# A change to a kernel

A Trainium2 kernel in raw Bass for eight cores. Each change is traced through the code before it is run; then its result is given, and at the end why.

## The inputs

From the reference program:

~~~python
kernel_name = 'mk_prb_d1_jaxref_1024_3d6b6d'
def setup_inputs(seed: int = 0):
    np.random.seed(seed)
    _w = jnp.asarray
    def _L0_attn_setup():
        import jax, jax.numpy as jnp
        import numpy as np
        D_K = 128
        key = jax.random.key(seed)
        ks = jax.random.split(key, 5)
        B, T, D = (4, 2048, 1024)
        scale = 0.02
        return {'x': jax.random.normal(ks[0], (B, T, D), dtype=jnp.float32), 'Wq': jax.random.normal(ks[1], (D, D_K), dtype=jnp.float32) * scale, 'Wk': jax.random.normal(ks[2], (D, D_K), dtype=jnp.float32) * scale, 'Wv': jax.random.normal(ks[3], (D, D_K), dtype=jnp.float32) * scale, 'Wo': jax.random.normal(ks[4], (D_K, D), dtype=jnp.float32) * scale}
    _L0_attn_in = _L0_attn_setup()
    def _L0_ffn_setup():
        import jax, jax.numpy as jnp
        import numpy as np
        B, S, D_MODEL, D_FF = (4, 2048, 1024, 4096)
        def _quantum_transform(hidden, theta, w_real, w_imag):
            imag = w_imag * jnp.sin(theta + hidden * 0.1)
            quantum_phase = jnp.cos(theta) * w_real + jnp.sin(theta) * w_imag
            return hidden + quantum_phase * imag * 0.1
        key = jax.random.key(seed)
        ks = jax.random.split(key, 8)
        return {'x': jax.random.normal(ks[0], (B, S, D_MODEL), dtype=jnp.float32), 'W1': jax.random.normal(ks[1], (D_MODEL, D_FF), dtype=jnp.float32) * (1.0 / np.sqrt(D_MODEL)), 'b1': jnp.zeros((D_FF,), dtype=jnp.float32), 'quantum_phases': jax.random.normal(ks[2], (D_FF,), dtype=jnp.float32) * (2.0 * np.pi), 'quantum_weights_real': jax.random.normal(ks[3], (D_FF,), dtype=jnp.float32) * 0.1, 'quantum_weights_imag': jax.random.normal(ks[4], (D_FF,), dtype=jnp.float32) * 0.1, 'W2': jax.random.normal(ks[5], (D_FF, D_MODEL), dtype=jnp.float32) * (1.0 / np.sqrt(D_FF)), 'b2': jnp.zeros((D_MODEL,), dtype=jnp.float32)}
    _L0_ffn_in = _L0_ffn_setup()
    _d = {
        "L0_attn_x": _L0_attn_in["x"],
        "L0_attn_Wq": _L0_attn_in["Wq"],
        "L0_attn_Wk": _L0_attn_in["Wk"],
        "L0_attn_Wv": _L0_attn_in["Wv"],
        "L0_attn_Wo": _L0_attn_in["Wo"],
        "L0_ffn_W1": _L0_ffn_in["W1"],
        "L0_ffn_b1": _L0_ffn_in["b1"],
        "L0_ffn_quantum_phases": _L0_ffn_in["quantum_phases"],
        "L0_ffn_quantum_weights_real": _L0_ffn_in["quantum_weights_real"],
        "L0_ffn_quantum_weights_imag": _L0_ffn_in["quantum_weights_imag"],
        "L0_ffn_W2": _L0_ffn_in["W2"],
        "L0_ffn_b2": _L0_ffn_in["b2"],
    }
    _x0 = _d["L0_attn_x"]
    _d["L0_attn_x"] = jax.random.normal(jax.random.fold_in(jax.random.key(seed), 1), (16, 2048, 1024), dtype=_x0.dtype)
    del _x0
    return _d
~~~

## The kernel

This version passes the check below. Parts that the changes do not touch are left out, as marked.

~~~python
import math
import numpy as np
import ml_dtypes
from contextlib import ExitStack
import concourse.bass as bass
import concourse.mybir as mybir
from concourse.bass_utils import run_bass_kernel_spmd
F32 = mybir.dt.float32
BF16 = mybir.dt.bfloat16
AF = mybir.ActivationFunctionType
ALU = mybir.AluOpType
AX = mybir.AxisListType
NCORE = 8
T = 2048
D = 1024
DK = 128
DFF = 4096
NSEQ = 2
NTOK = NSEQ * T
NCD = D // 128
NCF = DFF // 128
GT = 256
NG = NTOK // GT
GPS = T // GT
QSCALE = float(DK) ** -0.5
LNEPS = 1e-5
LAG = 5
NRB = 12
XBAR = 4
WARM = 140
VMASK = 6
RELU_ACT = 16
HEAD = 4
G0 = 3
NS = NG - G0
HALF = NCF // 2
S0 = G0 * NCF
RING = 8
SRING = 7
ZRING = 20
WRING = 4
TAIL = 13
LEAD = 12.0
RATE = 3.1
NWIDE = 8
PIECES = (1,) * 20 + (2,) * 6
NPIECE = len(PIECES)
FIRST = [sum(PIECES[:p]) for p in range(NPIECE)]
PIECE_OF = [p for p in range(NPIECE) for _ in range(PIECES[p])]
MAGIC = 1.5 * 2.0 ** 23
PI_HI = 3.140625
PI_LO = math.pi - PI_HI
UNITS = [(0, c) for c in range(HEAD)]
# ... lines 54 to 58 left out
def pair_at(k, i):
    return i if k % 2 == 0 else HALF - 1 - i
UNITS += [(g, pair_at(g - G0, i) + HALF * half) for g in range(G0, NG)
          for i in range(HALF) for half in range(2)]
NU = len(UNITS)
UNIT_OF = {gc: u for u, gc in enumerate(UNITS)}
FIRST_UNIT = {g: min(UNIT_OF[g, c] for c in range(NCF)) for g in range(NG)}
LAST_UNIT = {g: max(UNIT_OF[g, c] for c in range(NCF)) for g in range(NG)}
PASSES = [(g, a, b) for a, b in ((0, 6), (6, 12), (12, 18), (18, 25), (25, 32))
          for g in range(2)]
PASSES += [(g, 0, NCF) for g in range(2, G0)]
TURNS = [(UNIT_OF[g, c], c == a, c == b - 1, b == NCF)
         for g, a, b in PASSES for c in range(a, b)]
NT = len(TURNS)
QK_AT = {20: 0, 28: 1, 37: 2}
QK_AT.update({32 * (g - 1) + 3: g for g in range(XBAR - 1, NG)})
VV_AT = {slot + 1: g for slot, g in QK_AT.items()}
LOGITS_AT, PROBS_T_AT, MOVE_AT, EXP_AT, PV_AT = {}, {}, {}, {}, {}
LOAD_AT, STATS_AT, NORM_AT, TRANS_AT, RES_LOAD_AT, B2_AT, WO_AT = {}, {}, {}, {}, {}, {}, {}
LAGS = {}
def n_keys(J):
    return (J % 16 + 1) * 128
def n_seg(J):
    return (J % 16) // 4 + 1
def seg_w(J, si):
    return min(n_keys(J) - si * 512, 512)
def usual_lag(slot):
    return 9 if slot < 62 else LAG
# ... lines 87 to 126 left out
def second_turns():
    pass_end = [n for n in range(NT) if TURNS[n][2]]
    end_of = [min(e for e in pass_end if e >= n) for n in range(NT)]
    at, nxt = {}, 0
    for slot in range(S0 + 8):
        lag = LAGS.get(slot, LAG)
        while nxt < NT and slot - nxt >= lag:
            end = end_of[nxt]
            ns = [nxt] if nxt < end - 2 else list(range(nxt, end + 1))
            if len(ns) > 1 and slot < end + min(3, lag):
                break
            assert all(TURNS[n][0] < slot for n in ns)
            at.setdefault(slot, []).append(ns)
            nxt = ns[-1] + 1
    assert nxt == NT
    return at
TURNS_AT = second_turns()
PASS_START = [sum(b - a for _, a, b in PASSES[:p]) for p in range(11)]
WO_AFTER = {PASS_START[6] + 2: 0, PASS_START[7] + 2: 1}
# ... lines 146 to 149 left out
    for slot in sorted(TURNS_AT):
# ... lines 151 to 160 left out
TURN_DONE, BANK_DONE, EVICTED = count_turns()
EVICTS = len(EVICTED)
TURN_CALL = {n: ns[-1] for slot in TURNS_AT for ns in TURNS_AT[slot] for n in ns}
PASS_OF_TURN = [p for p, (g, a, b) in enumerate(PASSES) for _ in range(a, b)]
PASS_LAST = [sum(b - a for _, a, b in PASSES[:p + 1]) - 1 for p in range(len(PASSES))]
def ring_of_acts():
    free, buf, given = [(i, None) for i in range(NRB)], {}, {}
    for slot in range(S0 + 8):
        done = {HEAD - 1: range(0, HEAD - 1)}.get(slot, range(slot - 1, slot))
        for u in done:
            if 0 <= u < S0 and slot >= HEAD - 1:
                buf[u], given[u] = free.pop(0)
        for ns in TURNS_AT.get(slot, []):
            for n in ns:
                free.append((buf[TURNS[n][0]], ns[-1]))
    return buf, given
RB_OF, RB_GIVEN = ring_of_acts()
def on_act(u):
    return u >= S0 or (4 <= u < RELU_ACT and u % 2 == 0)
ACT_RELUS = [u for u in range(NU) if on_act(u)]
DVE_RELUS = [u for u in range(NU) if not on_act(u)]
RELU_NO = {u: i + 1 for us in (ACT_RELUS, DVE_RELUS) for i, u in enumerate(us)}
def products(k):
    ends = range(TAIL, HALF)
    order = [(m, i) for i in (0, 1) for m in (1, 2, 5)] + [(m, i) for i in (0, 1) for m in (3, 4)]
    order += [(m, i) for i in range(2, TAIL) for m in (1, 2, 5, 3, 4)]
    order += [(m, i) for m in (3, 4) for i in ends]
    order += [(m, i) for m in (2, 5) for i in (*ends, "o")] + [(1, i) for i in ends]
    n = len(order)
    order += [(m, i) for i in range(12) for m in (6, 7)]
# ... lines 191 to 193 left out
    for j, (m, i) in enumerate(order):
        at = LEAD + (j / RATE if j < n else slow + (j - n) * fast)
        yield S0 + 32 * k + int(at), m, i
PRODUCTS_AT = {}
for _k in range(NS):
    for _slot, _m, _i in products(_k):
        PRODUCTS_AT.setdefault(_slot, []).append((_k, _m, _i))
CHAINS = (3, 4, 2, 5, 1, 6, 7)
CHAIN_LAST = {3: HALF - 1, 4: HALF - 1, 2: "o", 5: "o", 1: HALF - 1, 6: "o", 7: "o"}
OUT_ORDER = {3: ((0, 1, 1),), 4: ((1, 0, 1),), 2: ((1, 1, -1), (1, 0, 1)),
             5: ((0, 0, -1), (0, 1, 1)), 1: ((1, 1, 1), (0, 0, 1)),
             6: ((1, 1, 1),), 7: ((0, 0, 1),)}
NOUT = 10
OUTS = [(m, tt, h, sign) for m in CHAINS for tt, h, sign in OUT_ORDER[m]]
LAST_OUT = {(tt, h): max(j for j, o in enumerate(OUTS) if o[1:3] == (tt, h))
            for tt in range(2) for h in range(2)}
LAST_SLOT = max(PRODUCTS_AT) + 1
def count_ring():
    seen, at = [0] * WRING, {}
    for k in range(NS):
        for i in range(HALF):
            j = pair_at(k, i) % WRING
            if k == 0 or i >= WRING:
                seen[j] += 2 if j == 3 else 1
            at[HALF * k + i] = seen[j]
    return at
RING_LOADS = count_ring()
BUILD = 66
def tiles_in_memory():
    free, ln, res = [], {4: (4, None)}, {}
    for slot in range(LAST_SLOT):
        if slot in LOAD_AT:
            ln[LOAD_AT[slot]] = free.pop(0)
        if slot in NORM_AT and (slot < 60 or ln[NORM_AT[slot]][0] < 4):
            free.append((ln[NORM_AT[slot]][0], ("norm", NORM_AT[slot])))
        if slot in RES_LOAD_AT:
# ... lines 230 to 242 left out
LN_BUF, RES_BUF = tiles_in_memory()
RES_X = {t: t for t in range(4)}
RES_X.update({t: RES_BUF[t][0] for t in RES_BUF})
def numbered(keys):
    return {key: i + 1 for i, key in enumerate(keys)}
LOGITS_NO = numbered(LOGITS_AT[s] for s in sorted(LOGITS_AT))
PROBS_T_NO = numbered(key for s in sorted(PROBS_T_AT) for key in PROBS_T_AT[s])
def count_loads():
    n, ln, res = [1, 1, 1, 1, 0], {t: 1 for t in range(4)}, {}
    for slot in range(LAST_SLOT):
# ... lines 253 to 255 left out
        if slot in LOAD_AT:
# ... lines 257 to 259 left out
        if slot in RES_LOAD_AT:
# ... lines 261 to 264 left out
LN_LAND, RES_LAND = count_loads()
def count_stores():
    n, at = [0] * 5, {}
    for tile in range(2 * NG):
        n[RES_X[tile]] += 1
        at[tile] = n[RES_X[tile]]
    return at, n
STORE_NO, STORES = count_stores()
B2_NO = STORE_NO
def banks_of_attention():
    uses = [("tr", 0), ("tr", 1), ("tr", 2), ("tr", 3), ("unit", 6), ("unit", 7)]
    def attention(slot):
        if slot in QK_AT:
            uses.append(("qk", QK_AT[slot]))
        if slot in VV_AT:
            uses.append(("vv", VV_AT[slot]))
        if slot in LOGITS_AT:
            uses.append(("logits",) + LOGITS_AT[slot])
        for key in PROBS_T_AT.get(slot, []):
            uses.append(("probs_t",) + key)
        if slot in PV_AT:
            uses.append(("pv", PV_AT[slot]))
    alone = 0
    for slot in range(LAST_SLOT):
        if slot == S0:
            alone = len(uses)
        if slot < 64:
            attention(slot)
        if slot in TRANS_AT and TRANS_AT[slot] < 2 * XBAR:
# ... lines 294 to 296 left out
    bank, before, held = {}, {}, [None, None]
# ... lines 298 to 301 left out
A_BANK, A_BEFORE, A_LAST = banks_of_attention()
def build_nc():
    nc = bass.Bass("TRN2", target_bir_lowering=False)
    def dram(name, shape, dt=F32, kind="ExternalInput"):
        return nc.dram_tensor(name, shape, dt, kind=kind).ap()
# ... lines 307 to 317 left out
    with ExitStack() as ctx:
        def sbuf(name, shape, dt=F32):
            return ctx.enter_context(nc.sbuf_tensor(name, shape, dt))
        def psum(name, shape, dt=F32):
            return ctx.enter_context(nc.psum_tensor(name, shape, dt))
        def sem(name):
            return ctx.enter_context(nc.semaphore(name))
        W1_sb = sbuf("W1_sb", [128, NCD * DFF], BF16)
        W2_sb = sbuf("W2_sb", [128, NCF * D], BF16)
# ... lines 327 to 336 left out
        X = [sbuf(f"X{i}", [128, D]) for i in range(5)]
# ... lines 338 to 363 left out
        s_first = sem("s_first")
        s_second = sem("s_second")
        s_tr = sem("s_tr")
        s_qk = sem("s_qk")
# ... lines 368 to 372 left out
        s_sin = sem("s_sin")
        s_relu_act = sem("s_relu_act")
        s_relu_dve = sem("s_relu_dve")
        s_k = sem("s_k")
# ... lines 377 to 404 left out
        l_h = [sem(f"l_h{i}") for i in range(4)]
        l_o = [[sem(f"l_o{i}{h}") for h in range(2)] for i in range(5)]
        s_pairs = sem("s_pairs")
        s_zfree = sem("s_zfree")
        s_chain = sem("s_chain")
        s_sums = sem("s_sums")
        s_differ = sem("s_differ")
        s_build = sem("s_build")
        s_kept = {6: sem("s_kept6"), 7: sem("s_kept7")}
# ... lines 414 to 425 left out
        def bank_of_unit(u):
            return first_bank[u] if u < NWIDE else psW[u % 2]
        def sines_of_unit(u):
            return first_sines[u] if u < NWIDE else ss[u % 2][:]
        def unit_before(u):
            return u - NWIDE if u < NWIDE + 2 else u - 2
        def w1_block(c, k):
            p = PIECE_OF[c]
            at = FIRST[p] * D + (k * PIECES[p] + c - FIRST[p]) * 128
            return W1_sb[:, at:at + 128]
        def w2_cols(c, h):
            return W2_sb[:, c * D + h * 512:c * D + (h + 1) * 512]
        def kept(m, c):
            at = (c if m == 6 else HALF * 2 + c) * 512
            return W2_sb[:, at:at + 512]
        def acts_of(n):
            at = 8 * D + (n % RING) * 512
            return W2_sb[:, at:at + 512]
        def sums_of(n):
            at = 12 * D + (n % SRING) * 512
            return W2_sb[:, at:at + 512]
        WoS_sb = W2_sb[:, 12 * D + SRING * 512:16 * D]
        def differ_of(n):
            r = n % ZRING
            return X[3][:].bitcast(BF16)[:, r * 256:(r + 1) * 256] if r < 8 else rb[r - 8][:]
        stage = X[4][:].bitcast(BF16)
        def ring_block(c, b):
            j = c % WRING
            if j < 3:
                at = 24 * D + (j * 5 + b) * 512
            elif b < 4:
                return stage[:, b * 512:(b + 1) * 512]
            else:
                at = 24 * D + 15 * 512
            return W2_sb[:, at:at + 512]
        def pair_done(n):
            k, i = divmod(n, HALF)
            return (s_pairs, TAIL * k + i + 1) if i < TAIL else (s_chain, 7 * k + 5)
        def differ_done(n):
            k, i = divmod(n, HALF)
            return (s_zfree, 3 * k + i // 4 + 1) if i < 12 else (s_chain, 7 * k + 7)
        def acts_out(k, m):
            return s_chain, 7 * k + CHAINS.index(m) + 1
        def outs_before(k):
            return EVICTS + NOUT * k
        def xn_columns(tile):
            g, tt = divmod(tile, 2)
            return xn[g % 3][:].rearrange("p (k n) -> p k n", k=NCD)[
                :, :, tt * 128:(tt + 1) * 128]
        def normed(tile):
            return {1: pr[:, 0:D], 2: pr[:, D:2 * D],
                    3: lg[:, 1024:1536].bitcast(BF16)}.get(tile, xn_tm[:])
        def bank_emptied(key):
# ... lines 479 to 491 left out
            return s_o, key[1] + 1
        def tensor(e):
            def idle_work(n):
                for _ in range(n):
                    e.matmul(psO[3][:, 0:128], diag[:], diag[:], start=True, stop=True,
                             skip_group_check=True)
            def take_bank(*key):
                if A_BEFORE[key] is not None:
                    e.wait_ge(*bank_emptied(A_BEFORE[key]))
                return psA[A_BANK[key]]
            def transpose_tokens(tile):
                e.wait_ge(s_norm, tile + 1)
                if tile == 0:
                    e.wait_ge(l_idn, 16)
                ps = take_bank("tr", tile)[:].bitcast(BF16)
                tm = normed(tile)
                for k in range(NCD):
                    mm = e.transpose(ps[:, k * 128:(k + 1) * 128],
                                     tm[:, k * 128:(k + 1) * 128], idn_sb[:])
                mm.then_inc(s_tr, 1)
            def wait_tokens(g):
                if g == 0:
                    e.wait_ge(s_xn_act, 2)
                elif g == 1:
                    e.wait_ge(s_xn_act, 3)
                    e.wait_ge(s_xn_dve, 1)
                elif g < XBAR:
                    e.wait_ge(s_xn_dve, 2 * g - 1)
                else:
                    e.wait_ge(l_xt, 16 * (2 * (g - XBAR) + 2))
# ... lines 522 to 537 left out
            def queries_keys(g):
                wait_tokens(g)
                if g == 0:
                    e.wait_ge(l_wqkv, 16)
                ps = take_bank("qk", g)
                for col, w in ((0, Wq_sb), (GT, Wk_sb)):
                    for k in range(NCD):
                        mm = e.matmul(
                            ps[:, col:col + GT], w[:, k * DK:(k + 1) * DK],
                            xn[g % 3][:, k * GT:(k + 1) * GT], start=(k == 0),
                            stop=(k == NCD - 1), skip_group_check=True)
                mm.then_inc(s_qk, 1)
            def values(g):
                ps = take_bank("vv", g)
                for tt in range(2):
                    for k in range(NCD):
                        mm = e.matmul(
                            ps[:, tt * 128:(tt + 1) * 128],
                            xn[g % 3][:, k * GT + tt * 128:k * GT + (tt + 1) * 128],
                            Wv_sb[:, k * DK:(k + 1) * DK], start=(k == 0),
                            stop=(k == NCD - 1), skip_group_check=True)
                mm.then_inc(s_vv, 1)
# ... lines 560 to 576 left out
            def probs_t(J, si):
                w = seg_w(J, si)
                e.wait_ge(s_diag, J + 1)
                ps = take_bank("probs_t", J, si)
                for c in range(w // 128):
                    mm = e.matmul(
                        ps[:, c * 128:(c + 1) * 128],
                        pr[:, si * 512 + c * 128:si * 512 + (c + 1) * 128], diag[:],
                        start=True, stop=True, skip_group_check=True)
                mm.then_inc(s_prt, 1)
# ... lines 587 to 600 left out
            def attention(slot):
                if slot in QK_AT:
                    queries_keys(QK_AT[slot])
                if slot in VV_AT:
                    values(VV_AT[slot])
                if slot in LOGITS_AT:
                    logits(*LOGITS_AT[slot])
                for key in PROBS_T_AT.get(slot, []):
                    probs_t(*key)
                if slot in PV_AT:
                    weighted(PV_AT[slot])
            def attention_out(g):
                if g == 0:
                    e.wait_ge(l_wo, 16)
                e.wait_ge(s_o, 2 * g + 2)
                for i in range(4):
                    tt, h = divmod(i, 2)
                    mm = e.matmul(
                        psO[i][:], o_fm[g % 2][:, tt * 128:(tt + 1) * 128],
                        Wo_sb[:, h * 512:(h + 1) * 512], start=False, stop=False,
                        skip_group_check=True)
                mm.then_inc(s_wo, 1)
            def second(ns):
                us = [TURNS[n][0] for n in ns]
                begins, ends = TURNS[ns[0]][1], TURNS[ns[-1]][2]
                for u in us:
                    g, c = UNITS[u]
                    e.wait_ge(s_relu_act if on_act(u) else s_relu_dve, RELU_NO[u])
                    if g == 0 and c == FIRST[PIECE_OF[c]]:
                        e.wait_ge(l_w2[PIECE_OF[c]], 16)
                for i in range(4):
                    tt, h = divmod(i, 2)
                    if begins and ns[0] == 0:
                        e.wait_ge(s_u, 2 + i + 1)
                    elif begins:
                        e.wait_ge(s_evict, EVICTED[ns[0] - 1, i])
                    for u in us:
                        c = UNITS[u][1]
                        mm = e.matmul(
                            psO[i][:], rb[RB_OF[u]][:, tt * 128:(tt + 1) * 128],
                            W2_sb[:, c * D + h * 512:c * D + (h + 1) * 512],
                            start=begins and u == us[0], stop=ends and u == us[-1],
                            skip_group_check=True)
                    if ends or i == 3:
                        mm.then_inc(s_second, 1)
                if ns[-1] in WO_AFTER:
                    attention_out(WO_AFTER[ns[-1]])
            def product(k, m, i):
# ... lines 649 to 655 left out
                if m == 6 and i != "o":
                    e.wait_ge(s_differ, n + 1)
                if k == 0 and (m, i) == (6, 0):
                    e.wait_ge(s_kept[7], HALF)
                    e.wait_ge(s_wos, 1)
                if i == 0:
                    if m == 6:
                        e.wait_ge(s_evict, outs_before(k) + 1)
                    elif m == 7:
                        e.wait_ge(s_evict, outs_before(k) + 2)
                    elif k > 0:
                        done = {1: 8, 2: 4, 5: 6, 3: 9, 4: 10}[m]
                        e.wait_ge(s_evict, outs_before(k - 1) + done)
                    elif m == 4:
                        e.wait_ge(*bank_emptied(A_LAST))
                    else:
                        e.wait_ge(s_evict, EVICTS)
                if i == "o":
# ... lines 674 to 677 left out
                    rhs = WoS_sb if h == 2 else Wo_sb[:, h * 512:(h + 1) * 512]
                elif m >= 6:
                    lhs = differ_of(n)[:, (m - 6) * 128:(m - 5) * 128]
                    rhs = kept(m, c)
                else:
                    at = {1: 1, 2: 3, 5: 0, 3: 0, 4: 3}[m] * 128
                    lhs = (acts_of(n) if m in (3, 4) else sums_of(n))[:, at:at + 128]
                    rhs = ring_block(c, phase.index(m))
                mm = e.matmul(bank[:], lhs, rhs, start=(i == 0 and m < 6),
                              stop=(i == CHAIN_LAST[m]), skip_group_check=True)
                if i == CHAIN_LAST[m]:
                    mm.then_inc(s_chain, 1)
                elif m == 4 and i < TAIL:
                    mm.then_inc(s_pairs, 1)
                elif m == 7 and i in (3, 7, 11):
                    mm.then_inc(s_zfree, 1)
            e.wait_ge(s_ones, 1)
# ... lines 695 to 699 left out
            for slot in range(LAST_SLOT):
                if slot < NU:
                    first(slot)
                if slot == HEAD - 1:
# ... lines 704 to 713 left out
                if slot in WO_AT:
                    attention_out(WO_AT[slot])
                for ns in TURNS_AT.get(slot, []):
                    second(ns)
                for key in PRODUCTS_AT.get(slot, []):
                    product(*key)
        def vector(e):
            def statistics(tile, buf):
                i = tile % 2
                if tile < 4:
                    e.wait_ge(l_h[tile], 16)
                else:
                    e.wait_ge(l_x[buf], 16 * LN_LAND[tile])
                e.bn_stats(bn[i][:, 0:6], X[buf][:, 0:512])
                if tile < 4:
                    e.wait_ge(l_x[tile], 16)
                e.bn_stats(bn[i][:, 6:12], X[buf][:, 512:1024]).then_inc(s_stats, 1)
                e.wait_ge(s_stats, 2 * tile + 1)
                e.bn_aggr(mv[i][:], bn[i][:]).then_inc(s_stats, 1)
                e.wait_ge(s_stats, 2 * tile + 2)
                e.tensor_scalar(rs[i][:, 0:1], mv[i][:, 1:2], LNEPS, None,
                                ALU.add).then_inc(s_eps, 1)
            def normalise(tile, buf):
                i = tile % 2
                e.wait_ge(s_pow, tile + 1)
                if 4 <= tile <= 2 * XBAR:
                    e.wait_ge(s_tr, 1 if tile == 4 else tile)
                elif tile > 2 * XBAR:
                    e.wait_ge(l_xt, 16 * (tile - 2 * XBAR))
                e.tensor_scalar(normed(tile), X[buf][:], mv[i][:, 0:1], rs[i][:, 1:2],
                                ALU.subtract, ALU.mult).then_inc(s_norm, 1)
            def copy_tokens(tile):
                e.wait_ge(s_tr, tile + 1)
                if tile >= 6:
                    e.wait_ge(s_first, LAST_UNIT[tile // 2 - 3] + 1)
                src = psA[A_BANK["tr", tile]][:].bitcast(BF16).rearrange(
                    "p (k n) -> p k n", k=NCD)
                e.tensor_copy(xn_columns(tile), src).then_inc(s_xn_dve, 1)
            def relu(u):
                c = UNITS[u][1]
                e.wait_ge(s_u, u + 1)
                if RB_GIVEN[u] is not None:
                    e.wait_ge(s_second, TURN_DONE[RB_GIVEN[u]])
                e.tensor_scalar(rb[RB_OF[u]][:], u2[u % 2][:], b1c[:, c:c + 1], 0.0,
                                ALU.add, ALU.max).then_inc(s_relu_dve, 1)
            def hidden(u):
                c = UNITS[u][1]
                e.wait_ge(s_sin, u + 1)
                if u >= 2:
                    if on_act(u - 2):
                        e.wait_ge(s_relu_act, RELU_NO[u - 2])
                    elif u < RELU_ACT + 2 or u >= S0:
                        e.wait_ge(s_relu_dve, RELU_NO[u - 2])
                e.scalar_tensor_tensor(
                    u2[u % 2][:], sines_of_unit(u), Rp_sb[:, c:c + 1],
                    bank_of_unit(u)[:, 0:GT], ALU.mult, ALU.add).then_inc(s_u, 1)
            def unit(u):
                if u >= 1 and not on_act(u - 1):
                    relu(u - 1)
                hidden(u)
            def combine(n):
                u = S0 + 2 * n + 1
                acts = acts_of(n)
                ap = acts.ap
                e.wait_ge(s_relu_act, RELU_NO[u])
                if n >= SRING:
                    e.wait_ge(*pair_done(n - SRING))
                else:
                    e.wait_ge(s_kept[6], 12 + n // 2 + 1)
                row = ap[0]
                twice = bass.AP(acts.tensor, acts.offset, [list(row), [128, 2], [0, 2], [1, 128]])
                other = bass.AP(acts.tensor, acts.offset + 256,
                                [list(row), [0, 2], [128, 2], [1, 128]])
                e.tensor_tensor(sums_of(n).rearrange("p (a b c) -> p a b c", a=2, b=2), twice,
                                other, ALU.add).then_inc(s_sums, 1)
                if n == 0:
                    for h in range(2):
                        e.wait_ge(l_o[3][h], 16)
                elif n == 8:
                    e.wait_ge(s_second, TURN_DONE[NT - 1])
                elif n >= ZRING:
                    e.wait_ge(*differ_done(n - ZRING))
                ends = bass.AP(acts.tensor, acts.offset, [list(row), [384, 2], [1, 128]])
                e.tensor_tensor(differ_of(n).rearrange("p (a c) -> p a c", a=2),
                                acts[:, 128:384].rearrange("p (a c) -> p a c", a=2), ends,
                                ALU.subtract).then_inc(s_differ, 1)
            def keep(m, c):
                row = c if m == 6 else HALF + c
                if m == 6:
                    if c == 0:
                        e.wait_ge(l_plain, 16 * 8)
                    e.wait_ge(s_build, 3 * (c + 1))
                else:
                    e.wait_ge(s_build, 3 * (c // 2 + 1))
                if c > 0:
                    e.wait_ge(s_kept[m], c)
                e.wait_ge(s_second, TURN_DONE[TURN_CALL[NCF * (G0 - 1) + row]])
                e.tensor_tensor(kept(m, c), w2_cols(row, 0), w2_cols(row, 1),
                                ALU.add).then_inc(s_kept[m], 1)
            def outs(k, m):
                for j, (mm, tt, h, sign) in enumerate(OUTS):
                    if mm != m:
                        continue
                    tile = 2 * (G0 + k) + tt
                    buf = RES_X[tile]
                    before = [jj for jj in range(j) if OUTS[jj][1:3] == (tt, h)]
                    e.wait_ge(*acts_out(k, m))
                    if before:
                        e.wait_ge(s_evict, outs_before(k) + before[-1] + 1)
                    else:
                        e.wait_ge(l_b2[buf], 16 * B2_NO[tile])
                    cols = X[buf][:, h * 512:(h + 1) * 512]
                    e.tensor_tensor(cols, cols, chain_bank[m][:],
                                    ALU.add if sign > 0 else ALU.subtract).then_inc(s_evict, 1)
            def see_logits(J, si):
                w = seg_w(J, si)
                ends = si == n_seg(J) - 1
                apart = ends and J >= VMASK
                ps = psA[A_BANK["logits", J, si]]
                e.wait_ge(s_logits, LOGITS_NO[J, si])
                if si == 0 and J > 0:
                    e.wait_ge(s_exp, J)
                seen = w - 128 if apart else w
                if seen:
                    op = e.tensor_scalar(
                        lg[:, si * 512:si * 512 + seen], ps[:, 0:seen], 1.0, None,
                        ALU.mult, ALU.max, accum_out=mx[:, si:si + 1])
                top = si if seen else si - 1
                if apart:
                    top += 1
                    own = lg[:, si * 512 + seen:si * 512 + w]
                    e.tensor_tensor(own, ps[:, seen:w], mask_sb[:],
                                    ALU.add).then_inc(s_own, 1)
                    e.wait_ge(s_own, J - VMASK + 1)
                    op = e.tensor_reduce(mx[:, top:top + 1], own, AX.X, ALU.max)
                op.then_inc(s_seen, 1)
                if ends:
                    e.wait_ge(s_seen, LOGITS_NO[J, si])
                    e.tensor_reduce(mx[:, 5:6], mx[:, 0:top + 1], AX.X, ALU.max,
                                    negate=True).then_inc(s_max, 1)
            def normalise_probs(J):
                n = n_keys(J)
                e.wait_ge(s_exp, J + 1)
                e.reciprocal(sm[J % 2][:, 1:2], sm[J % 2][:, 0:1]).then_inc(s_sum, 1)
                e.wait_ge(s_sum, J + 1)
                if J >= 2 * (XBAR - 1):
                    e.tensor_scalar(pr[:, 0:n], pr[:, 0:n], sm[J % 2][:, 1:2], None,
                                    ALU.mult).then_inc(s_diag, 1)
                else:
                    if J == 0:
                        e.wait_ge(s_tr, 4)
                    else:
                        e.wait_ge(s_prt, PROBS_T_NO[J - 1, n_seg(J - 1) - 1])
                    e.tensor_scalar(diag[:], idn_sb[:], sm[J % 2][:, 1:2], None,
                                    ALU.mult).then_inc(s_diag, 1)
            def attention(slot):
                if slot == 22:
                    e.wait_ge(s_tr, 4)
                if slot in LOGITS_AT:
                    see_logits(*LOGITS_AT[slot])
                if slot in EXP_AT:
                    normalise_probs(EXP_AT[slot])
            def evict(ns):
                g = UNITS[TURNS[ns[0]][0]][0]
                for i in range(4):
                    tt, h = divmod(i, 2)
                    tile = 2 * g + tt
                    buf = RES_X[tile]
                    e.wait_ge(s_second, BANK_DONE[ns[-1], i])
                    if TURNS[ns[-1]][3]:
                        e.wait_ge(l_b2[buf], 16 * B2_NO[tile])
                    e.tensor_tensor(X[buf][:, h * 512:(h + 1) * 512], psO[i][:],
                                    X[buf][:, h * 512:(h + 1) * 512],
                                    ALU.add).then_inc(s_evict, 1)
# ... lines 888 to 891 left out
            e.wait_ge(s_angle, 1)
            e.tensor_scalar(tmp[0], tmp[0], MAGIC, None, ALU.subtract).then_inc(s_angle, 1)
            e.wait_ge(s_angle, 2)
            e.scalar_tensor_tensor(tmp[1], tmp[0], -PI_HI, thc, ALU.mult,
# ... lines 896 to 902 left out
            e.wait_ge(s_phase, 2)
            e.tensor_tensor(tmp[4], tmp[4], tmp[5], ALU.add).then_inc(s_phase, 1)
            e.wait_ge(s_phase, 3)
            e.scalar_tensor_tensor(Rp_sb[:], tmp[4], 0.1, wic, ALU.mult,
                                   ALU.mult).then_inc(s_phase, 1)
            e.scalar_tensor_tensor(ph_sb[:], b1c, 0.1, tmp[1], ALU.mult,
                                   ALU.add).then_inc(s_phase, 1)
            statistics(0, 0)
            statistics(1, 1)
            normalise(0, 0)
            normalise(1, 1)
            statistics(2, 2)
            statistics(3, 3)
            normalise(2, 2)
            normalise(3, 3)
            for slot in range(LAST_SLOT):
                if slot == HEAD - 1:
                    copy_tokens(3)
                    e.wait_ge(s_phase, 5)
                    for u in range(HEAD):
                        unit(u)
                elif HEAD <= slot < NU:
                    if slot >= S0 + 3 and (slot - S0) % 2 == 1:
                        combine((slot - S0 - 3) // 2)
                    unit(slot)
                elif slot == NU + 1:
                    combine(HALF * NS - 1)
                if slot < 64:
                    attention(slot)
                if slot in STATS_AT:
                    statistics(STATS_AT[slot], LN_BUF[STATS_AT[slot]][0])
                if slot in NORM_AT:
                    normalise(NORM_AT[slot], LN_BUF[NORM_AT[slot]][0])
                if slot in TRANS_AT and TRANS_AT[slot] < 2 * XBAR:
                    copy_tokens(TRANS_AT[slot])
                if slot >= 64:
                    attention(slot)
                for ns in TURNS_AT.get(slot, []):
                    if TURNS[ns[-1]][2]:
                        evict(ns)
                if slot == S0 + 10:
                    e.wait_ge(s_kept[6], HALF)
                    e.tensor_tensor(WoS_sb, Wo_sb[:, 0:512], Wo_sb[:, 512:D],
                                    ALU.add).then_inc(s_wos, 1)
                if slot >= BUILD + 8 and slot % 2 == 0 and (slot - BUILD - 8) // 2 < HALF:
                    keep(6, (slot - BUILD - 8) // 2)
                if 0 <= slot - (S0 - HALF + 8) < HALF:
                    keep(7, slot - (S0 - HALF + 8))
                for k, m, i in PRODUCTS_AT.get(slot, []):
                    if i == CHAIN_LAST[m]:
                        outs(k, m)
        def scalar(e):
            def copy_tokens(tile):
                e.wait_ge(s_tr, tile + 1)
                src = psA[A_BANK["tr", tile]][:].bitcast(BF16).rearrange(
                    "p (k n) -> p k n", k=NCD)
                e.copy(xn_columns(tile), src).then_inc(s_xn_act, 1)
            def sines(u):
                c = UNITS[u][1]
                e.wait_ge(s_first, u + 1)
                if u == 0:
                    e.wait_ge(s_phase, 5)
                if u >= NWIDE:
                    e.wait_ge(s_u, unit_before(u) + 1)
                e.activation(sines_of_unit(u), bank_of_unit(u)[:, 0:GT], AF.Sin, scale=0.1,
                             bias=ph_sb[:, c:c + 1]).then_inc(s_sin, 1)
            def relu(u):
                c = UNITS[u][1]
                e.wait_ge(s_u, u + 1)
                if u >= S0:
                    n, half = divmod(u - S0, 2)
                    if n < RING and half == 0:
                        e.wait_ge(s_kept[6], 8 + n // 2 + 1)
                    if n >= RING and half == 0:
                        e.wait_ge(*pair_done(n - RING))
                    acts = acts_of(n)[:, half * GT:(half + 1) * GT]
                else:
                    if RB_GIVEN[u] is not None:
                        e.wait_ge(s_second, TURN_DONE[RB_GIVEN[u]])
                    acts = rb[RB_OF[u]][:]
                e.activation(acts, u2[u % 2][:], AF.Relu,
                             bias=b1c[:, c:c + 1]).then_inc(s_relu_act, 1)
            def queries_keys(g):
                ps = psA[A_BANK["qk", g]]
                pos = (g % GPS) * GT
                e.wait_ge(s_qk, g + 1)
                e.activation(Q_fm[:], ps[:, 0:GT], AF.Copy, scale=QSCALE)
                e.copy(K_fm[:, pos:pos + GT], ps[:, GT:2 * GT]).then_inc(s_k, 1)
            def values(g):
                pos = (g % GPS) * GT
                e.wait_ge(s_vv, g + 1)
                e.copy(V_tm[:, pos:pos + GT],
                       psA[A_BANK["vv", g]][:, 0:GT]).then_inc(s_v, 1)
            def probs_t(J, si):
                w = seg_w(J, si)
                e.wait_ge(s_prt, PROBS_T_NO[J, si])
                e.copy(pT[:, si * 512:si * 512 + w],
                       psA[A_BANK["probs_t", J, si]][:, 0:w]).then_inc(s_pt, 1)
            def weighted(J):
                g, half = divmod(J, 2)
                e.wait_ge(s_pv, J + 1)
                if g >= G0 + 2:
                    e.wait_ge(*acts_out(g - 2 - G0, 7))
                elif g >= 2:
                    e.wait_ge(s_wo, g - 1)
                e.copy(o_fm[g % 2][:, half * 128:(half + 1) * 128],
                       psA[A_BANK["pv", J]][:, 0:128]).then_inc(s_o, 1)
            def exponentials(J):
                n = n_keys(J)
                e.preload_act_table_set("exp_and_others")
                e.wait_ge(s_max, J + 1)
                if J == 0:
                    e.wait_ge(s_tr, 3)
                elif J <= 2 * (XBAR - 1):
                    e.wait_ge(s_prt, PROBS_T_NO[J - 1, n_seg(J - 1) - 1])
                else:
                    e.wait_ge(l_pt, 16 * (J - 2 * (XBAR - 1)))
                e.activation(pr[:, 0:n], lg[:, 0:n], AF.Exp, bias=mx[:, 5:6],
                             accum_out=sm[J % 2][:, 0:1]).then_inc(s_exp, 1)
                e.preload_act_table_set("trig_and_small")
            def attention(slot):
                if slot in QK_AT:
                    queries_keys(QK_AT[slot])
                if slot in VV_AT:
                    values(VV_AT[slot])
                for key in PROBS_T_AT.get(slot, []):
                    probs_t(*key)
                if slot in PV_AT:
                    weighted(PV_AT[slot])
                if slot in EXP_AT:
                    exponentials(EXP_AT[slot])
            e.dma_start(idn_sb[:], idn).then_inc(l_idn, 16)
            for tile in range(4):
                e.dma_start(X[tile][:, 512:D],
                            x_in[tile * 128:(tile + 1) * 128, 512:D]).then_inc(l_x[tile], 16)
            e.preload_act_table_set("trig_and_small")
            e.wait_ge(s_angle, 4)
            e.activation(tmp[2], tmp[1], AF.Sin)
            e.activation(tmp[3], tmp[1], AF.Sin, bias=fc_sb[:, 0:1]).then_inc(s_trig, 1)
            copy_tokens(0)
            copy_tokens(1)
            for slot in range(LAST_SLOT):
                if slot < NU:
                    sines(slot)
                if slot == HEAD - 1:
                    copy_tokens(2)
                if HEAD <= slot <= NU and on_act(slot - 1):
                    relu(slot - 1)
                attention(slot)
        def gpsimd(e):
            def load_w1(*pieces):
                for p in pieces:
                    cols = NCD * PIECES[p] * 128
                    src = w1[FIRST[p] * 128 * D:FIRST[p] * 128 * D + 128 * cols].rearrange(
                        "(p c) -> p c", p=128)
                    e.dma_start(W1_sb[:, FIRST[p] * D:FIRST[p] * D + cols],
                                src).then_inc(l_w1[p], 16)
            def load_w2(*pieces):
                for p in pieces:
                    cols = PIECES[p] * D
                    src = w2[FIRST[p] * 128 * D:FIRST[p] * 128 * D + 128 * cols].rearrange(
                        "(p c) -> p c", p=128)
                    e.dma_start(W2_sb[:, FIRST[p] * D:FIRST[p] * D + cols],
                                src).then_inc(l_w2[p], 16)
            def power(tile):
                i = tile % 2
                e.wait_ge(s_eps, tile + 1)
                e.tensor_tensor(rs[i][:, 1:2], rs[i][:, 0:1], fc_sb[:, 1:2],
                                ALU.pow).then_inc(s_pow, 1)
            def add_b2(tile):
                buf = RES_X[tile]
                if tile >= 4:
                    e.wait_ge(l_x[buf], 16 * RES_LAND[tile])
                e.dma_start(X[buf][:], b2rep, accum_op=ALU.add).then_inc(l_b2[buf], 16)
            def build(c):
                lo, hi = c, HALF + c
                if c == 0:
                    e.wait_ge(s_norm, 8)
                e.wait_ge(l_w2[PIECE_OF[lo]], 16)
                e.wait_ge(l_w2[PIECE_OF[hi]], 16)
                for b, (x, y, op) in enumerate((
                        (w2_cols(lo, 0), w2_cols(hi, 1), ALU.add),
                        (w2_cols(lo, 1), w2_cols(hi, 1), ALU.subtract),
                        (w2_cols(hi, 0), w2_cols(lo, 0), ALU.subtract))):
                    n = 3 * c + b
                    if n >= 4:
                        e.wait_ge(l_stage[n % 4], 16 * (n // 4))
                    e.tensor_tensor(stage[:, n % 4 * 512:(n % 4 + 1) * 512], x, y,
                                    op).then_inc(s_build, 1)
            e.wait_ge(l_h[0], 16)
            e.wait_ge(l_x[0], 16)
            load_w1(0, 1, 2)
            e.wait_ge(l_const, 16)
            power(0)
            load_w1(3)
            power(1)
            load_w1(4, 5, 6)
            power(2)
            load_w2(0)
            power(3)
            load_w2(1)
            load_w1(7)
            load_w2(2, 3, 4, 5)
            load_w1(8, 9, 10, 11)
            e.dma_start(Wqkv_sb[:], wqkv).then_inc(l_wqkv, 16)
            load_w1(12)
            load_w2(6, 7)
            load_w1(13)
            load_w2(8, 9, 10, 11)
            load_w1(14, 15, 16, 17, 18)
            load_w2(12, 13)
            load_w1(19)
            load_w2(14, 15, 16, 17)
            load_w1(20)
            e.dma_start(Wo_sb[:], wo).then_inc(l_wo, 16)
            load_w1(21, 22)
            load_w2(18, 19, 20)
            load_w1(23)
            load_w2(21, 22)
            load_w1(24, 25)
            load_w2(23, 24, 25)
            for slot in range(LAST_SLOT):
                if slot in STATS_AT:
                    power(STATS_AT[slot])
                if slot in B2_AT:
                    add_b2(B2_AT[slot])
                if slot >= BUILD and slot < BUILD + 2 * HALF and (slot - BUILD) % 2 == 0:
                    build((slot - BUILD) // 2)
                for ns in TURNS_AT.get(slot, []):
                    if ns[-1] in B2_AFTER:
                        g = B2_AFTER[ns[-1]]
                        for tt in range(2):
                            e.wait_ge(s_evict, EVICTED[PASS_LAST[6 + g], 2 * tt + 1])
                            add_b2(2 * g + tt)
        def sync(e):
            def load_x(tile, buf):
                e.dma_start(X[buf][:],
                            x_in[tile * 128:(tile + 1) * 128, :]).then_inc(l_x[buf], 16)
            def wait_emptied(buf, by):
                kind, tile = by
                if kind == "norm":
                    e.wait_ge(s_norm, tile + 1)
                else:
                    e.wait_ge(l_o[buf][0], 16 * STORE_NO[tile])
                    e.wait_ge(l_o[buf][1], 16 * STORE_NO[tile])
            def move_tokens(tile):
                e.wait_ge(s_norm, tile + 1)
                e.wait_ge(s_first, LAST_UNIT[tile // 2 - 3] + 1)
                e.dma_start_transpose(xn_columns(tile), xn_tm[:]).then_inc(l_xt, 16)
            def move_probs(J):
                n = n_keys(J)
                dst = pT[:, 0:n].rearrange("p (c q) -> p c q", q=128)
                e.wait_ge(s_diag, J + 1)
                e.wait_ge(s_pv, J)
                e.dma_start_transpose(dst, pr[:, 0:n]).then_inc(l_pt, 16)
            def store_outs(k, m):
                for j, (mm, tt, h, _) in enumerate(OUTS):
                    if mm != m or LAST_OUT[tt, h] != j:
                        continue
                    tile = 2 * (G0 + k) + tt
                    buf = RES_X[tile]
                    e.wait_ge(s_evict, outs_before(k) + j + 1)
                    e.dma_start(out[tile * 128:(tile + 1) * 128, h * 512:(h + 1) * 512],
                                X[buf][:, h * 512:(h + 1) * 512]).then_inc(l_o[buf][h], 16)
            def store(ns):
                g = UNITS[TURNS[ns[0]][0]][0]
                for i in range(4):
                    tt, h = divmod(i, 2)
                    tile = 2 * g + tt
                    buf = RES_X[tile]
                    e.wait_ge(s_evict, EVICTED[ns[-1], i])
                    e.dma_start(out[tile * 128:(tile + 1) * 128, h * 512:(h + 1) * 512],
                                X[buf][:, h * 512:(h + 1) * 512]).then_inc(l_o[buf][h], 16)
            def keep_plain(half, c):
                row = HALF * half + c
                src = W2_sb[:, row * D:(row + 4) * D].rearrange("p (c n) -> p c n", c=4)[
                    :, :, half * 512:(half + 1) * 512]
                dst = ws[c * 128:(c + 4) * 128, (1 + half) * 512:(2 + half) * 512].rearrange(
                    "(c p) n -> p c n", p=128)
                for p in range(PIECE_OF[row], PIECE_OF[row + 3] + 1):
                    e.wait_ge(l_w2[p], 16)
                e.dma_start(dst, src).then_inc(l_plain, 16)
            def keep_built(c):
                for b, block in enumerate((0, 3, 4)):
                    n = 3 * c + b
                    e.wait_ge(s_build, n + 1)
                    e.dma_start(ws[c * 128:(c + 1) * 128, block * 512:(block + 1) * 512],
                                stage[:, n % 4 * 512:(n % 4 + 1) * 512]).then_inc(
                                    l_stage[n % 4], 16)
            def load_ring(c):
                rows = ws[c * 128:(c + 1) * 128, :]
                if c % WRING < 3:
                    at = 24 * D + c % WRING * 2560
                    e.dma_start(W2_sb[:, at:at + 2560], rows).then_inc(l_ring[c % WRING], 16)
                else:
                    e.dma_start(stage, rows[:, 0:2048]).then_inc(l_ring[3], 16)
                    e.dma_start(ring_block(c, 4), rows[:, 2048:2560]).then_inc(l_ring[3], 16)
            e.dma_start(fp_sb[:], fpar).then_inc(l_const, 16)
            for tile in range(4):
                e.dma_start(X[tile][:, 0:512],
                            x_in[tile * 128:(tile + 1) * 128, 0:512]).then_inc(l_h[tile], 16)
            e.dma_start(mask_sb[:], maskd).then_inc(l_mask, 16)
            for slot in range(LAST_SLOT):
                if slot == 16:
# ... lines 1207 to 1227 left out
                if slot > BUILD and slot <= BUILD + 2 * HALF and (slot - BUILD) % 2 == 0:
                    keep_built((slot - BUILD) // 2 - 1)
                if slot == S0 + 8:
                    e.wait_ge(s_kept[7], HALF)
                    for j in range(4):
# ... lines 1233 to 1241 left out
            for buf in range(5):
                for h in range(2):
                    e.wait_ge(l_o[buf][h], 16 * STORES[buf])
        with nc.Block() as block:
            @block.sync
            def _(e):
                sync(e)
            @block.gpsimd
            def _(e):
                gpsimd(e)
            @block.vector
            def _(e):
                vector(e)
            @block.scalar
            def _(e):
                scalar(e)
            @block.tensor
            def _(e):
                tensor(e)
    return nc
def kernel(L0_attn_x, L0_attn_Wq, L0_attn_Wk, L0_attn_Wv, L0_attn_Wo,
# ... lines 1263 to 1270 left out
    def by_piece(w, axes):
        return np.concatenate([np.ascontiguousarray(
            w(slice(128 * FIRST[p], 128 * (FIRST[p] + PIECES[p]))).transpose(axes)
        ).reshape(-1) for p in range(NPIECE)])
# ... lines 1275 to 1293 left out
    for i in range(NCORE):
# ... lines 1295 to 1298 left out
        })
    res = run_bass_kernel_spmd(nc, in_maps, core_ids=list(range(NCORE)))
    outs = [r["out"].reshape(NSEQ, T, D) for r in res.results]
    return np.ascontiguousarray(np.concatenate(outs, axis=0))
~~~

## The check

Each version is built for the chip and then run in the instruction-level simulator with its race detector on. The run must end, and the outputs must be finite and agree with the reference within bounds. A version can fail by a data race, a semaphore race, a deadlock, NaN or inf, wrong values, a read of memory that it has not written, or a refusal by the build. The simulator fills memory that was never written with NaN and refuses most reads of bytes that still belong to an earlier tile. The race detector takes semaphore waits and drains, with what follows from them, as order. Queue order serves between TensorE's matmuls and transposes, except in the row-tile case below; on another engine it does not order a compute instruction's write after an earlier compute instruction's read, whatever the distance. It also counts as data races, when nothing orders them, two engines on one PSUM bank and 32-partition quadrant, reads included; two matmuls from different row tiles of one tiling mode into one bank and quadrant; and two Pool instructions in which different Q7 cores both read or both write the same 16 partitions, the cores being counted from each operand's start partition. A wait on an engine's compute instruction covers its earlier compute instructions. Most reads of SBUF or PSUM bytes last written under another tensor's name are refused, padding included.

## Change 1, to the kernel above

~~~diff
--- before.py
+++ after.py
@@ -786,17 +786,6 @@
                                 [list(row), [0, 2], [128, 2], [1, 128]])
                 e.tensor_tensor(sums_of(n).rearrange("p (a b c) -> p a b c", a=2, b=2), twice,
                                 other, ALU.add).then_inc(s_sums, 1)
-                if n == 0:
-                    for h in range(2):
-                        e.wait_ge(l_o[3][h], 16)
-                elif n == 8:
-                    e.wait_ge(s_second, TURN_DONE[NT - 1])
-                elif n >= ZRING:
-                    e.wait_ge(*differ_done(n - ZRING))
-                ends = bass.AP(acts.tensor, acts.offset, [list(row), [384, 2], [1, 128]])
-                e.tensor_tensor(differ_of(n).rearrange("p (a c) -> p a c", a=2),
-                                acts[:, 128:384].rearrange("p (a c) -> p a c", a=2), ends,
-                                ALU.subtract).then_inc(s_differ, 1)
             def keep(m, c):
                 row = c if m == 6 else HALF + c
                 if m == 6:
@@ -1089,6 +1078,22 @@
                         e.wait_ge(l_stage[n % 4], 16 * (n // 4))
                     e.tensor_tensor(stage[:, n % 4 * 512:(n % 4 + 1) * 512], x, y,
                                     op).then_inc(s_build, 1)
+            def differ(n):
+                u = S0 + 2 * n + 1
+                acts = acts_of(n)
+                row = acts.ap[0]
+                e.wait_ge(s_relu_act, RELU_NO[u])
+                if n == 0:
+                    for h in range(2):
+                        e.wait_ge(l_o[3][h], 16)
+                elif n == 8:
+                    e.wait_ge(s_second, TURN_DONE[NT - 1])
+                elif n >= ZRING:
+                    e.wait_ge(*differ_done(n - ZRING))
+                ends = bass.AP(acts.tensor, acts.offset, [list(row), [384, 2], [1, 128]])
+                e.tensor_tensor(differ_of(n).rearrange("p (a c) -> p a c", a=2),
+                                acts[:, 128:384].rearrange("p (a c) -> p a c", a=2), ends,
+                                ALU.subtract).then_inc(s_differ, 1)
             e.wait_ge(l_h[0], 16)
             e.wait_ge(l_x[0], 16)
             load_w1(0, 1, 2)
@@ -1128,6 +1133,8 @@
                     add_b2(B2_AT[slot])
                 if slot >= BUILD and slot < BUILD + 2 * HALF and (slot - BUILD) % 2 == 0:
                     build((slot - BUILD) // 2)
+                if slot >= S0 + 3 and (slot - S0) % 2 == 1 and slot <= NU + 1:
+                    differ((slot - S0 - 3) // 2)
                 for ns in TURNS_AT.get(slot, []):
                     if ns[-1] in B2_AFTER:
                         g = B2_AFTER[ns[-1]]
~~~

### Trace

1. The hunks.
- Hunk 1 (vector, `combine`): removes the wait on `l_o[3][h]`, on `s_second`, on `differ_done(n - ZRING)`, and the subtract from `acts_of(n)` into `differ_of(n)` that increments `s_differ`. The sum stays.
- Hunk 2 (gpsimd): adds `differ(n)` with those waits, the same subtract, and a wait on `s_relu_act`.
- Hunk 3 (gpsimd loop): calls `differ((slot - S0 - 3) // 2)` at odd offsets from S0 + 3 to NU + 1.

2. Trip counts. `S0 = 96` and `NS = 13`, so `NU` is 96 + 416 = 512. `differ` runs at slot 99 (n = 0), 101 (n = 1), ..., 513 (n = 208 - 1 = 207). That is 208 calls, one per `combine`. `s_differ` rises by one in order, so `e.wait_ge(s_differ, n + 1)` keeps its meaning. Counting closes.

3. Operands. The subtract reads two SBUF views of `W2_sb` and writes `X[3]` or `rb`, all 128 partitions from partition 0. The Trainium skill bars Pool from PSUM; no PSUM operand is here. Each Q7 core keeps its own 16 partitions for every operand. The inputs are there: `RELU_NO[S0 + 2n + 1]` covers both halves, because half 0 is an earlier ScalarE instruction.

4. Does the output overwrite something live? For n < 8 the target is `X[3]`, tile 3's residual. The two `l_o[3]` waits moved along and cover its store. For n = 8 the `s_second` wait covers the last TensorE read of `rb`, and writes of `rb` precede those reads. For n >= 20, `differ_done(n - 20)` is `s_zfree` or `s_chain` from a product with m = 7, after m = 6 on the same TensorE queue. These waits travelled whole; the output side closes.

5. Could Pool now block itself? `differ(0)` at slot 99 needs tile 3 stored, which needs `add_b2(3)`. That is queued by `B2_AFTER` during group 1's passes; turns 0 to 63 end those passes, near slot 66. `differ(20)` at slot 139 needs (7, 7) of k = 0, which needs `outs(0, 3)` and so `l_b2`. The placement of `B2_AT` is left out, so this remains unshown; no cycle appears in the printed lines.

6. Input side: who overwrites `acts_of(n)`? The ring has 8 entries, so relu units for n + 8 write the same 512 columns on ScalarE. The waits there are `e.wait_ge(s_u, u + 1)` and `e.wait_ge(*pair_done(n - RING))`. Before the change, the subtract sat on VectorE ahead of `hidden(u)` for the later unit, so `s_u` covered it. Now the reader is on Pool. Does `pair_done` cover it?

7. `pair_done(n)` is `s_pairs` from product (4, i) for i < 13, or `s_chain` reaching 7k + 5 for i >= 13. The only printed TensorE wait on `s_differ` is under `m == 6 and i != "o"`. In `products`, every (6, i) comes after all m = 1..5 entries, so (4, i) and the first five chains precede the (6, i) of the same k. Earlier (6, ·) entries on the queue belong to k - 1 and cover older differences only. `s_sums` counts VectorE alone. `pair_done` therefore does not order `differ(n)`.

8. Is there a route through another Pool increment? `s_pow` from `power`, waited by `normalise` on VectorE, would cover earlier Pool instructions and then reach ScalarE by `s_u`. Its slots are partly left out, so take the end. Tokens of group 15 are needed at slot 32·14 + 3 = 451 (`QK_AT[451]` = 15), hence no `power` serves later slots. `differ(192)` sits at slot 483; the overwrite for n = 200 is unit 96 + 400 = 496. `build` ended by slot 96. `add_b2` is a DMA whose completion count says nothing of the Pool subtract's end.

9. Check that trip with numbers. n = 192 is k = 12, i = 0. ScalarE at unit 496 waits `s_u` >= 497 and `s_pairs` >= 13·12 + 1 = 157. (4, 0) of k = 12 comes near slot 96 + 384 + 14 = 494; (6, 0) near slot 518. Nothing in the 496 wait set carries `s_differ` >= 193. Pool's read of columns `acts[:, 128:384]` and the ends may still be pending while ScalarE writes columns 0:256. The printed waits leave this read and write unordered on every schedule.

10. Weighing. The counts, operands and output side hold. The read of the activation ring by Pool lost the order that VectorE's queue plus `s_u` gave it, and no printed wait replaces it. Step 5's unseen placement is only a possibility. The forecast is a data race between the Pool subtract and the later ScalarE relu on the `W2_sb` activation ring.

Verdict before the run: it fails with a data race (chance of passing: 5 in 100).

### Result

The version failed with a data race.

~~~text
RaceCondition: Single-core race (core 0)
WRITE(W2_sb) without proper synchronization with prior op READ(W2_sb) which is Pool instruction #128, but this WRITE is only synchronized with Pool instructions through #127.
Prior Instruction I-1200 :  PL TensorTensor out=[dt.bfloat16@X3_set+1024:[[2048, 128], [1, 256]]] in=[dt.bfloat16@W2_sb_set+10368:[[32768, 128], [1, 256]], dt.bfloat16@W2_sb_set+10240:[[32768, 128], [384, 2], [1, 128]]] op=AluOpType.subtract  update:S[s_differ]++1
Current Instruction I-6228 : ACT Activation out=[dt.bfloat16@W2_sb_set+10240:[[32768, 128], [1, 256]]] in=[dt.float32@u20_set:[[256, 128], [1, 256]], dt.float32@fp_sb_set+12:[[136, 128], [1, 1]], 1, 0] func=ActivationFunctionType.Relu  update:S[s_relu_act]++1
~~~

## Trying a fix

Steps 6 to 9 found it. W2_sb offset 10240 is 8·1024 + 4·512, and X3 offset 1024 is 4·256: Pool #128 is `differ(4)`, raced by ScalarE's half-0 relu for n = 12. ScalarE must wait for `s_differ`; half 1 follows in its queue.

~~~diff
--- before.py
+++ after.py
@@ -965,4 +965,5 @@
                     if n >= RING and half == 0:
                         e.wait_ge(*pair_done(n - RING))
+                        e.wait_ge(s_differ, n - RING + 1)
                     acts = acts_of(n)[:, half * GT:(half + 1) * GT]
                 else:
~~~

`s_differ` reaches n - 7 only when `differ(n - 8)` has read all four blocks, so both relu halves come after it. The new edge can deadlock if Pool is held: `differ` for n stands at slot 99 + 2n, fourteen slots before ScalarE needs it, but `add_b2` and `power` share that queue and part of their placement is left out. The printed timing leaves room, and the other reads of the differences keep their waits, so a pass is likely. Chance of passing: 83 in 100.

The patched version passed the check.

The run confirms that the new wait closes the race, and it met no deadlock from `add_b2` or `power`; the patched version was not run on a chip. The patch cures the fault. It takes nothing back from the change: in the kernel before it ScalarE's refill already came after the subtract, through `s_u`, and the subtract stays on Pool. The message shows n = 4 and n = 12: n = 44, overwritten by n = 52, fits the two offsets as well, but not the message's `fp_sb` column 12, since `pair_at(3, 4)` is 11.

## Why change 1 failed

The rule is the message's own: a write must be ordered after the earlier read, and waits that cover Pool only up to the instruction before it do not do that. Formerly the subtract sat on VectorE ahead of the later `hidden(u)`, so ScalarE's wait on `s_u` covered it. A chip could be harmed too: the Trainium skill's architecture overview says engines are independent and synchronise only through semaphores, so a late Pool would subtract newer activations (not run).

The trace in hindsight. The forecast was right. Steps 6 and 7 decided it: the reader moved off VectorE, and `pair_done` does not carry `s_differ`. Step 9 showed it from the printed waits for n = 192, overwritten by unit 496.

Step 5 is false in "needs (7, 7) of k = 0": `differ_done(0)` is `s_zfree` >= 1, first raised by (7, 3). Its (7, 0) also needs `s_evict` at `outs_before(0) + 2`, so chain 4's output as well as chain 3's.

Step 5's slot 66 and `B2_AT` rested on left-out lines, as did step 8's end of `power`, step 9's slot 518 for (6, 0) and step 7's unseen part of `product`. The patched version's pass settles step 5's blocking doubt.

To carry over. When a reader of a ring buffer moves to another engine, check each wait guarding the buffer's next write: if it covered the reader only through the old engine's queue, the write needs a new order after the moved read, from that instruction's own semaphore or from another wait that can only be met after it.
